# A change to a kernel

A Trainium2 kernel in raw Bass. Each change is traced through the code before it is run; then its result is given, and at the end why.

## The inputs

From the reference program:

~~~python
kernel_name = 'mk_xattn_ffn_d2_seqx_r8_8733a9'
~~~

The reference program's inputs, by name, type and shape:

~~~text
x: float32 [8, 128, 128]
ctx_1024: float32 [8, 128, 128]
L0_xattn_wqg: float32 [128]
L0_xattn_bqg: float32 [128]
L0_xattn_wkg: float32 [128]
L0_xattn_bkg: float32 [128]
L0_xattn_wvg: float32 [128]
L0_xattn_bvg: float32 [128]
L0_xattn_wql: float32 [128]
L0_xattn_bql: float32 [128]
L0_xattn_wkl: float32 [128]
L0_xattn_bkl: float32 [128]
L0_xattn_wvl: float32 [128]
L0_xattn_bvl: float32 [128]
L0_xattn_wp: float32 [128]
L0_xattn_bp: float32 [128]
L0_ffn_sim_matrix: float32 [128, 16]
L0_ffn_gates: float32 [16]
L0_ffn_q_proj: float32 [16, 128, 64]
L0_ffn_k_proj: float32 [16, 128, 64]
L0_ffn_v_proj: float32 [16, 128, 64]
L0_ffn_o_proj: float32 [16, 64, 128]
L1_xattn_Wk: float32 [128, 128]
L1_xattn_bk: float32 [128]
L1_xattn_Wq: float32 [128, 128]
L1_xattn_bq: float32 [128]
L1_xattn_Wc: float32 [128, 128]
L1_xattn_bc: float32 [128]
L1_ffn_Wg: float32 [128, 8]
L1_ffn_W1: float32 [8, 128, 176]
L1_ffn_W2: float32 [8, 128, 176]
L1_ffn_W3: float32 [8, 176, 128]
L1_ffn_Ws1: float32 [128, 352]
L1_ffn_Ws2: float32 [128, 352]
L1_ffn_Ws3: float32 [352, 128]
~~~

## The kernel

This version passes the check below. Parts that the changes do not touch are left out, as marked.

~~~python
import math
from contextlib import ExitStack
import concourse.bass as bass
from concourse import mybir
F32 = mybir.dt.float32
F32R = mybir.dt.float32r
BF16 = mybir.dt.bfloat16
I32 = mybir.dt.int32
U32 = mybir.dt.uint32
ALU = mybir.AluOpType
ACT = mybir.ActivationFunctionType
AX = mybir.AxisListType
NB = 8
T = 128
C = 128
H0, D0 = 4, 32
E0, HD = 16, 64
H1, D1 = 16, 8
E1, HID = 8, 176
HS = 2 * HID
HALF = NB // 2
EPS = 1e-5
NEG = -1e30
RUP = HS + E1 * HID
NSHARED = HS // 128
NROUTED = E1 * HID // 128
NCH = NSHARED + NROUTED + 1
S0_SCALE = C ** -0.5
A_SCALE = HD ** -0.5
S1_SCALE = D1 ** -0.5
Q3 = 4 * NB + 3
NU = 2 * NB
F4 = Q3 + 20
# ... lines 34 to 39 stand in the diff
    a = ap.unsqueeze(axis)
    shape = list(a.shape)
    shape[axis] = n
    return a.to_broadcast(shape)
def build(nc, x_d, ctx_d, ctxT_d, cols_d, rows_d, kv_d, wattn_d, wqkv_d, wo_d, wa_d, wb_d, wdn_d, wg_d, out_d):
    starts, ends = {}, {}
    with ExitStack() as ctx:
        def sb(name, shape, dt=F32):
            t = ctx.enter_context(nc.sbuf_tensor(name, shape, dt))
            ends[name] = nc.sbuf_base
            starts[name] = nc.sbuf_base - math.prod(shape[1:]) * mybir.dt.size(dt)
            return t
        def over(name, shape, dt, under, skip=0):
            at = starts[under] + skip
            assert at + math.prod(shape[1:]) * mybir.dt.size(dt) <= ends[under]
            return nc.alloc_sbuf_tensor_at(name, shape, dt, offset=at)
        def sem(name):
            return ctx.enter_context(nc.semaphore(name))
# ... lines 58 to 71 left out
        wdn = sb("wdn", [128, NCH, C])
        wg = sb("wg", [C, E1])
        ident = sb("ident", [128, 128])
# ... lines 75 to 81 left out
        part8 = sb("part8", [128, E1])
# ... lines 83 to 86 left out
        selw = sb("selw", [128, E1, HID], BF16)
# ... lines 88 to 99 left out
        cm = sb("cm", [C, 2, 2 * HALF])
        cs = sb("cs", [C, 2, 2 * HALF])
        sim2 = sb("sim2", [C, E0])
        simn = sb("simn", [C, E0])
        sgate = sb("sgate", [128, E0])
        lg = sb("lg", [T, NB, E0])
        ga = sb("ga", [T, NB, E0])
        f1 = sb("f1", [T, NB, E0])
        f2 = sb("f2", [T, NB, E0])
        gv = sb("gv", [T, 6, NB])
        best = sb("best", [T, HALF, 8])
        where = sb("where", [T, HALF, 8], U32)
        wheref = sb("wheref", [T, HALF, 2])
        gin = sb("gin", [T, NB, E0])
        gex = sb("gex", [T, NB, E0])
# ... lines 115 to 122 stand in the diff
        qkT = sb("qkT", [HD, 2, 2, T])
        s2 = sb("s2", [T, 2, T])
        mx2 = sb("mx2", [T, NB])
        nmx2 = sb("nmx2", [T, NB])
        den2 = sb("den2", [T, NB])
        rden2 = sb("rden2", [T, NB])
        pn = sb("pn", [T, 2, T])
        pT2 = sb("pT2", [T, 2, T])
        aT = sb("aT", [2 * HD, 2, T])
        m16 = sb("m16", [128, E0])
        mixT = sb("mixT", [2 * HD, E0 // 2, T])
        qf = sb("qf", [T, C])
        qsp = sb("qsp", [T, 16, 4, D1])
        ks = sb("ks", [128, NB, 4, T], F32R)
        qs = sb("qs", [128, NB, 4, T], F32R)
        xn3T = sb("xn3T", [C, T])
        vm = sb("vm", [T, 2, H1, 32])
        ksp = sb("ksp", [T, NB * H1, 4, D1])
        exT = sb("exT", [T, 2, 4, 4 * T])
        negm = sb("negm", [T, 2, 4, 4])
        msp = sb("msp", [T, 4, 32])
        mT = sb("mT", [128, 2, T], F32R)
        ysb = sb("ysb", [128, 4, T])
        ry = sb("ry", [T, H1])
        yq = sb("yq", [T, H1, D1])
        yT = sb("yT", [C, 2, T])
        vT = exT[:, 0, :, :].rearrange("p a n -> p (a n)").rearrange("p (v n) -> p v n", v=2)
        bd = exT[:, 1, :, :].rearrange("p a n -> p (a n)").rearrange("p (f v i n) -> p f v i n", f=2, v=2, i=HALF)
        early = mixT[:, :, :].rearrange("p r t -> p (r t)")
        sc = early[:, 0:512].rearrange("p (f v i e) -> p f v i e", f=2, v=2, i=HALF)
# ... lines 153 to 158 stand in the diff
        walo = over("walo", [C, RUP], F32R, "wa")
        wblo = over("wblo", [C, RUP], F32R, "wb")
        wdlo = over("wdlo", [128, NCH, C], F32R, "wdn")
        wahi = over("wahi", [C, RUP], F32R, "ksp")
        wbhi = over("wbhi", [C, RUP], F32R, "ksp", 4 * RUP)
        wdhi = sb("wdhi", [128, NCH, C], F32R)
        hparts = qs[:, :, :, :].rearrange("p b g t -> p (b g t)").rearrange("p (k n) -> p k n", n=4 * T)
        hhi, hlo = hparts[:, 0:3, :], hparts[:, 3:6, :]
        psum = ctx.enter_context(nc.psum_tensor("psum", [128, 8, 512], F32))
        PB = [psum[:, i, :] for i in (0, 4, 1, 5, 2, 6, 7, 3)]
        score_pair, turned_pair = psum[:, 0:2, :], psum[:, 2:4, :]
        ld_x = [sem(f"ld_x{i}") for i in range(2)]
        ld_ctx = [sem(f"ld_ctx{i}") for i in range(2)]
        ld_vec = sem("ld_vec")
# ... lines 173 to 195 left out
        rb_ready = sem("rb_ready"); hm_ready = sem("hm_ready"); qkv_done = sem("qkv_done")
# ... lines 197 to 199 left out
        mix_ready = sem("mix_ready"); o_ready = sem("o_ready")
        kp_ready = sem("kp_ready"); ksp_ready = sem("ksp_ready"); ksT_ps = sem("ksT_ps"); ks_ready = sem("ks_ready")
        xn3_ready = sem("xn3_ready"); xn3T_ps = sem("xn3T_ps"); xn3T_ready = sem("xn3T_ready")
        qp_ready = sem("qp_ready"); qsp_ready = sem("qsp_ready"); qsT_ps = sem("qsT_ps"); qs_ready = sem("qs_ready")
        vm_ready = sem("vm_ready")
        s3_ready = sem("s3_ready"); mx3_ready = sem("mx3_ready"); msp_ready = sem("msp_ready")
        mT_ps = sem("mT_ps"); mT_ready = sem("mT_ready"); sT_ready = sem("sT_ready"); ex_ready = sem("ex_ready")
        pv_done = sem("pv_done"); y_ready = sem("y_ready"); z_ps = sem("z_ps"); z_used = sem("z_used"); yT_ps = sem("yT_ps")
        yT_ready = sem("yT_ready"); c_ready = sem("c_ready"); x3_stats = sem("x3_stats")
        xn4_ready = sem("xn4_ready"); xn4T_ps = sem("xn4T_ps"); xn4T_ready = sem("xn4T_ready")
        rt_ps = sem("rt_ps"); rt_used = sem("rt_used"); rin_ready = sem("rin_ready"); rex_ready = sem("rex_ready")
        wparts_ready = sem("wparts_ready"); wT_ps = sem("wT_ps"); wT_ready = sem("wT_ready")
        up_ready = sem("up_ready"); gated_ready = sem("gated_ready"); prod_ready = sem("prod_ready")
        hid_ready = sem("hid_ready"); hhi_ready = sem("hhi_ready"); hlo_ready = sem("hlo_ready")
# ... lines 214 to 219 stand in the diff
            return slice(D0 * h, D0 * h + D0)
        def chunk_rows(ch):
            return min(128, RUP - 128 * ch)
        def is_routed(k):
# ... lines 224 to 229 stand in the diff
            return Q3 + 2 * (HALF * hf + HALF - 1) + 10
        def quarter(j):
            return slice(32 * j, 32 * j + 32)
        def score_bank(j):
            return 2 * (j % 2)
        def turned_score_bank(j):
            return 4 + 3 * (j % 2)
        def key_bank(hf):
            return 0 if hf else 5
        def turned_key_bank(b):
            return (6, 7, 7, 3, 7, 3, 7, 3)[b]
        def keys_of(hf):
            return slice(HALF * H1 * hf, HALF * H1 * hf + HALF * H1)
        def query_bank(b):
            return 7 if b < HALF else 6
# ... lines 245 to 251 stand in the diff
            else:
                eng.wait_ge(hid_ready, k + 1)
        block = ctx.enter_context(nc.Block())
        @block.sync
        def _(sp):
            sp.dma_start(xr[:, bs(0), :], x_d[:, bs(0), :]).then_inc(ld_x[0], 16)
            sp.dma_start(cx[:, bs(0), :], ctx_d[:, bs(0), :]).then_inc(ld_ctx[0], 16)
            sp.dma_start(xr[:, bs(1), :], x_d[:, bs(1), :]).then_inc(ld_x[1], 16)
            sp.dma_start(cx[:, bs(1), :], ctx_d[:, bs(1), :]).then_inc(ld_ctx[1], 16)
            sp.dma_start(rowv[:, :], rows_d.partition_broadcast(128)).then_inc(ld_vec, 16)
            sp.dma_start(cxT[:, :], ctxT_d).then_inc(ld_ctxT, 16)
            sp.dma_start(wattn[:, :, :], wattn_d).then_inc(ld_attn, 16)
            sp.dma_start(wqkv[:, :, :], wqkv_d).then_inc(ld_qkv, 16)
            sp.dma_start(wo[:, :, :], wo_d).then_inc(ld_o, 16)
            sp.dma_start(wa[:, :], wa_d).then_inc(ld_up, 16)
            sp.dma_start(wb[:, :], wb_d).then_inc(ld_up, 16)
            sp.dma_start(wg[:, :], wg_d).then_inc(ld_up, 16)
# ... lines 269 to 277 stand in the diff
            steps = [0]
            def link(ins):
                steps[0] += 1
                ins.then_inc(pool_step, 1)
                pool.wait_ge(pool_step, steps[0])
            link(nc.gpsimd.memset(ident[:, :], 0.0))
            nc.gpsimd.affine_select(out=ident[:, :], in_=ident[:, :], compare_op=ALU.not_equal, fill=1.0, base=0,
                                    pattern=[[-1, 128]], channel_multiplier=1).then_inc(c_id, 1)
            nc.gpsimd.memset(m16[:, :], -0.5).then_inc(c_pool, 1)
            nc.gpsimd.iota(orderi[:, :], [[1, E0]], base=0, channel_multiplier=0).then_inc(c_pool, 1)
            def power(dst, src, signal):
                nc.gpsimd.tensor_tensor(dst, src, m16[:, 0:src.shape[1]], ALU.pow).then_inc(signal, 1)
            def rstd_of(n, k, b0, b1):
                pool.wait_ge(ve_ready, n)
                power(rstd[:, k, b0:b1], ve[:, k, b0:b1], rstd_ready)
# ... lines 293 to 297 left out
            link(nc.gpsimd.memset(causal[:, :], 0.0))
# ... lines 299 to 306 left out
            nc.gpsimd.memset(wparts[:, :, :], 0.0).then_inc(zeroed, 1)
            nc.gpsimd.memset(msp[:, :, :], 0.0).then_inc(zeroed, 1)
            link(nc.gpsimd.memset(vm[:, :, :, :], 0.0))
            link(nc.gpsimd.memset(vm[:, :, :, D1:D1 + 1], 1.0))
# ... lines 311 to 321 left out
            def split_weights(ch):
                n = chunk_rows(ch)
                c = slice(128 * ch, 128 * ch + n)
                pool.wait_ge(whi_ready, ch + 1)
                low_part(walo[:, c], wa[:, c], wahi[:, c])
                low_part(wblo[:, c], wb[:, c], wbhi[:, c])
                low_part(wdlo[0:n, ch, :], wdn[0:n, ch, :], wdhi[0:n, ch, :]).then_inc(wlo_ready, 1)
            for b in range(NB):
# ... lines 330 to 333 left out
                if b < NCH // 2:
# ... lines 335 to 340 left out
            def split_hidden(k):
                n = chunk_rows(k % NCH)
# ... lines 343 to 345 left out
                low_part(hlo[0:n, k % 3, :], hid[0:n, k % 2, :], hhi[0:n, k % 3, :]).then_inc(hlo_ready, 1)
            for s in range(Q3, LAST):
# ... lines 348 to 352 left out
                for hf in range(2):
                    if s == tail(hf):
# ... lines 355 to 358 left out
        def _(act):
            act.dma_start(colsim[:, :], cols_d).then_inc(ld_vec, 16)
            for h in range(H0):
                act.dma_start(kv[head_rows(h), :, :].rearrange("p v e -> p (v e)"), kv_d[h, :].partition_broadcast(D0)).then_inc(ld_vec, 16)
# ... lines 363 to 371 left out
            def take_xn2T(hf):
                act.wait_ge(xn2T_ps, hf + 1)
                nc.scalar.activation(xn2T[:, bs(hf), :].rearrange("p b t -> p (b t)"), PB[6 + hf][:, :], ACT.Copy).then_inc(xn2T_ready, 1)
# ... lines 375 to 377 left out
            def take_rwT(hf):
                act.wait_ge(rwT_ps, hf + 1)
                nc.scalar.activation(rwT[:, bs(hf), :].rearrange("p b t -> p (b t)"), PB[7 if hf else 2][:, 0:256].bitcast(BF16), ACT.Copy).then_inc(rwT_ready, 1)
            def high_keys(hf):
                act.wait_ge(kp_ready, hf + 1)
                nc.scalar.activation(ksp[:, keys_of(hf), 0:4:2, :].bitcast(F32R), bc(PB[key_bank(hf)][:, :].rearrange("p (h d) -> p h d", d=D1), 2, 2),
                                     ACT.Copy).then_inc(khi_ready, 1)
            def repeat_low_keys(hf):
                act.wait_ge(klo_ready, hf + 1)
                nc.scalar.activation(ksp[:, keys_of(hf), 3, :], ksp[:, keys_of(hf), 1, :], ACT.Copy).then_inc(ksp_ready, 1)
            def take_ks(b):
                act.wait_ge(ksT_ps, b + 1)
                nc.scalar.activation(ks[:, b, :, :].rearrange("p g t -> p (g t)"), PB[turned_key_bank(b)][:, :], ACT.Copy).then_inc(ks_ready, 1)
# ... lines 391 to 396 left out
            nc.scalar.activation(identb[:, :], ident[:, :], ACT.Copy)
            nc.scalar.activation(sel[:, :, :], bc(part16[:, :], 2, 128), ACT.Copy).then_inc(c_sel, 1)
# ... lines 399 to 408 left out
            def wide_marks():
                nc.scalar.activation(sel2[:, :, :, :].rearrange("p r j d -> p (r j) d"), bc(part16[:, :], 2, HD), ACT.Copy)
                nc.scalar.activation(selw[:, :, :], bc(part8[:, :], 2, HID), ACT.Copy).then_inc(c_sel, 1)
                nc.scalar.activation(sel4[:, :, :], bc(part4[:, :], 2, 128), ACT.Copy).then_inc(c_sel, 1)
            def take_qkv(b):
                act.wait_ge(qkv_done, 4 * b + 4)
# ... lines 415 to 417 left out
                nc.scalar.activation(qk[:, b % 2, :], bank[:, 0:2 * HD], ACT.Copy)
                nc.scalar.activation(v2[:, b % 2, :, :], bc(bank[:, 2 * HD:3 * HD], 1, 2), ACT.Copy).then_inc(qk_ready, 1)
            def take_qkT(b):
# ... lines 421 to 423 left out
                nc.scalar.activation(qkT[:, b % 2, :, :].rearrange("p a t -> p (a t)"), PB[1][0:HD, 0:2 * T], ACT.Copy).then_inc(qkT_ready, 1)
# ... lines 425 to 431 left out
            def take_pT(b):
# ... lines 433 to 435 left out
                nc.scalar.activation(pT2[:, b % 2, :], PB[3][:, 0:T], ACT.Copy).then_inc(pT2_ready, 1)
            def take_aT(b):
# ... lines 438 to 440 left out
                nc.scalar.activation(aT[:, b % 2, :], PB[3][:, 0:T], ACT.Copy).then_inc(aT_ready, 1)
            def take_xn3T(b):
# ... lines 443 to 445 left out
                nc.scalar.activation(xn3T[:, :], PB[query_bank(b)][:, 0:T], ACT.Copy).then_inc(xn3T_ready, 1)
            def take_qs(b):
                act.wait_ge(qsT_ps, b + 1)
                nc.scalar.activation(qs[:, b, :, :].rearrange("p g t -> p (g t)"), PB[query_bank(b)][:, :], ACT.Copy).then_inc(qs_ready, 1)
# ... lines 450 to 455 left out
            def take_mT(b):
# ... lines 457 to 459 left out
                nc.scalar.activation(mT[:, b % 2, :], PB[1][:, 0:T], ACT.Copy).then_inc(mT_ready, 1)
            def take_y(b):
# ... lines 462 to 464 left out
                nc.scalar.activation(ysb[:, :, :].rearrange("p g t -> p (g t)"), PB[3][:, :], ACT.Copy).then_inc(y_ready, 1)
            def take_yT(b):
# ... lines 467 to 469 left out
                nc.scalar.activation(yT[:, b % 2, :], PB[1][:, T:2 * T], ACT.Copy).then_inc(yT_ready, 1)
            def take_x3(b):
                act.wait_ge(x3_stats, b + 1)
                nc.scalar.activation(xr[:, b, :], PB[5][:, 0:C], ACT.Copy).then_inc(x3_ready, 1)
            def take_xn4T(hf):
                act.wait_ge(xn4T_ps, hf + 1)
                nc.scalar.activation(xn4T[:, 512 * hf:512 * hf + 512], PB[router_bank(hf)][:, :], ACT.Copy).then_inc(xn4T_ready, 1)
                act.wait_ge(xn4T_ready, hf + 1)
                nc.scalar.activation(x4hi[:, 512 * hf:512 * hf + 512], xn4T[:, 512 * hf:512 * hf + 512], ACT.Copy).then_inc(x4hi_ready, 1)
            def high_weights(ch):
                n = chunk_rows(ch)
                c = slice(128 * ch, 128 * ch + n)
                if ch == 0:
                    act.wait_ge(ld_up, 48)
                    act.wait_ge(ld_dn, 32)
                    act.wait_ge(ksT_ps, NB)
                nc.scalar.activation(wahi[:, c], wa[:, c], ACT.Copy)
                nc.scalar.activation(wbhi[:, c], wb[:, c], ACT.Copy)
                nc.scalar.activation(wdhi[0:n, ch, :], wdn[0:n, ch, :], ACT.Copy).then_inc(whi_ready, 1)
            def high_hidden(k):
                n = chunk_rows(k % NCH)
                act.wait_ge(hid_ready, k + 1)
                if k >= 3:
                    act.wait_ge(down_done, k - 2)
                nc.scalar.activation(hhi[0:n, k % 3, :], hid[0:n, k % 2, :], ACT.Copy).then_inc(hhi_ready, 1)
            def router_exp(hf):
# ... lines 496 to 503 stand in the diff
                    b_read(act, k - 2)
                n = chunk_rows(k % NCH)
                nc.scalar.activation(gated[0:n, k % 2, :], PB[0 if k % 2 == 0 else 2][0:n, :], ACT.Silu).then_inc(gated_ready, 1)
            def result(hf):
                act.wait_ge(down_done, NCH * (hf + 1))
                nc.scalar.activation(outT[:, hf, :], PB[5 if hf else 6][:, :], ACT.Copy).then_inc(out_ready, 1)
            for s in range(LAST):
                if s - F4 in (NCH + 3, 2 * NCH + 3):
                    result(0 if s - F4 == NCH + 3 else 1)
                if s < 2:
                    take_ks(6 + s)
                if s == 2:
                    wide_marks()
                if s == 5:
# ... lines 518 to 548 left out
                for hf in range(2):
                    if s == tail(hf):
                        take_xn4T(hf)
                    if s == tail(hf) + 2:
# ... lines 553 to 555 left out
                if 0 <= s - W4 < NCH:
                    high_weights(s - W4)
                if 0 <= s - F4 < 2 * NCH:
                    silu(s - F4)
                if 0 <= s - F4 - 1 < 2 * NCH:
                    high_hidden(s - F4 - 1)
        @block.vector
        def _(dve):
            steps = [0]
            def link(ins):
                steps[0] += 1
                ins.then_inc(dve_step, 1)
                dve.wait_ge(dve_step, steps[0])
            V = nc.vector
            def stats(k, b0, b1):
                for b in range(b0, b1):
                    ins = V.bn_stats(st[:, k, b, :], xr[:, b, :])
                link(ins)
                spread_of(k, b0, b1)
            def spread_of(k, b0, b1):
                for b in range(b0, b1):
                    ins = V.bn_aggr(mv[:, k, b, :], st[:, k, b, :])
                link(ins)
                V.tensor_scalar(ve[:, k, b0:b1], mv[:, k, b0:b1, 1], EPS, None, ALU.add).then_inc(ve_ready, 1)
            def normalise(dst, k, b0, b1, n, signal):
                dve.wait_ge(rstd_ready, n)
                for b in range(b0, b1):
                    ins = V.tensor_scalar(dst[:, b, :], xr[:, b, :], mv[:, k, b, 0:1], rstd[:, k, b:b + 1],
                                          ALU.subtract, ALU.mult)
                ins.then_inc(signal, 1)
            def eight_best(e):
                for i in range(HALF):
                    ins = V.max(best[:, i, :], lg[:, i, 0:e])
                link(ins)
            def places(e):
                for i in range(HALF):
                    ins = V.max_index(where[:, i, :], best[:, i, :], lg[:, i, 0:e])
                link(ins)
                link(V.tensor_copy(wheref[:, :, :], where[:, :, 0:2]))
            def two_best(e):
                a, b = f1[:, 0:HALF, 0:e], f2[:, 0:HALF, 0:e]
                V.tensor_tensor(a, bc(wheref[:, :, 0], 2, e), bc(order[:, 0:e], 1, HALF), ALU.is_equal)
                link(V.tensor_tensor(b, bc(wheref[:, :, 1], 2, e), bc(order[:, 0:e], 1, HALF), ALU.is_equal))
                link(V.tensor_tensor(a, a, b, ALU.add))
            def weigh(e, n, mask):
                p = rw[:, 0:n, 0:e]
# ... lines 602 to 608 stand in the diff
                    part = into[:, b0:b0 + n, j * e:j * e + e]
                    ins = V.tensor_copy(part, p)
                    if j < 2:
                        link(ins)
                        link(V.tensor_tensor(p, p, part, ALU.subtract))
                return ins
            def prepare():
                dve.wait_ge(ld_vec, 16 * 6)
                dve.wait_ge(c_ones, 1)
                V.tensor_scalar(wp2[:, :], cols[:, WP:WP + 1], 2.0, None, ALU.mult)
                V.tensor_scalar(rows[:, R_BQ, :], rows[:, R_BQ, :], S1_SCALE, None, ALU.mult)
                V.tensor_scalar(kb[:, 0, :], kv[:, 1, :], float(T), None, ALU.mult)
                V.tensor_scalar(kb[:, 1, :], kv[:, 3, :], float(T), None, ALU.mult)
                V.tensor_tensor(sim2[:, :], sim, sim, ALU.mult).then_inc(sim2_ready, 1)
            def marks():
                dve.wait_ge(c_id, 1)
                V.tensor_reduce(part16[:, :], ident[:, 0:3 * E0].rearrange("p (m e) -> p e m", m=3), AX.X, ALU.add)
                V.tensor_reduce(part8[:, :], ident[:, 0:3 * E1].rearrange("p (m e) -> p e m", m=3), AX.X, ALU.add)
                V.tensor_reduce(part4[:, :], ident[:, :].rearrange("p (j a g) -> p g j a", j=4, a=8)[:, :, :, 0:2], AX.XY, ALU.add).then_inc(c_part, 1)
# ... lines 628 to 630 left out
            def gate_levels():
                dve.wait_ge(egate_ready, 1)
                link(V.tensor_scalar(sgate[:, :], sgate[:, :], 1.0, None, ALU.add))
                V.reciprocal(sgate[:, :], sgate[:, :])
            def key_terms(hf):
                dve.wait_ge(k1_ready, hf + 1)
                for v in range(2):
                    ins = V.tensor_tensor(kw[:, hf, v, :, :], PB[1 + 2 * hf][:, 0:HALF * D0].rearrange("p (b e) -> p b e", e=D0),
                                          bc(kv[:, 2 * v, :], 1, HALF), ALU.mult)
                ins.then_inc(k1_used, 1)
                dve.wait_ge(k1_used, hf + 1)
                for v in range(2):
                    ins = V.tensor_tensor(kw[:, hf, v, :, :], kw[:, hf, v, :, :], bc(kb[:, v, :], 1, HALF), ALU.add)
                link(ins)
                for v, q in enumerate((BQG, BQL)):
                    V.tensor_scalar(kw[:, hf, v, :, :], kw[:, hf, v, :, :], cols[:, q:q + 1], None, ALU.mult)
            def channel_scores(hf, step):
                w = sc[:, hf, :, :, :].rearrange("p v i e -> p (v i) e")
                if step == 0:
# ... lines 650 to 653 left out
                    for v in range(2):
                        V.tensor_tensor(sc[:, hf, v, :, :], qk_sum, bc(kv[:, 2 * v, :], 1, HALF), ALU.mult)
                    for v in range(2):
                        ins = V.tensor_tensor(sc2[:, hf, v, :, :], bc(q_sum, 2, D0), bc(kv[:, 2 * v + 1, :], 1, HALF), ALU.mult)
                    ins.then_inc(s_used, 1)
                if step == 1:
                    dve.wait_ge(s_used, hf + 1)
                    link(V.tensor_tensor(sc[:, hf, :, :, :], sc[:, hf, :, :, :], sc2[:, hf, :, :, :], ALU.add))
                    for v, q in enumerate((WQG, WQL)):
                        ins = V.scalar_tensor_tensor(out=sc[:, hf, v, :, :], in0=sc[:, hf, v, :, :], scalar=cols[:, q:q + 1],
                                                     in1=kw[:, hf, v, :, :], op0=ALU.mult, op1=ALU.add)
                    link(ins)
                if step == 2:
                    link(V.tensor_reduce(cm[:, hf, :], w, AX.X, ALU.max))
                    V.tensor_tensor(w, w, bc(cm[:, hf, :], 2, D0), ALU.subtract).then_inc(sc_ready, 1)
# ... lines 669 to 672 left out
            def channel_softmax(hf):
# ... lines 674 to 677 left out
                link(V.tensor_reduce(cs[:, hf, :], e, AX.X, ALU.add))
                link(V.reciprocal(cs[:, hf, :], cs[:, hf, :]))
                link(V.scalar_tensor_tensor(out=w, in0=e, scalar=wp2[:, 0:1], in1=bc(cs[:, hf, :], 2, D0), op0=ALU.mult, op1=ALU.mult))
# ... lines 681 to 692 left out
            def norms(hf):
                n = hn[:, bs(hf)]
                link(V.tensor_tensor(n, rstd[:, 1, bs(hf)], rstd[:, 1, bs(hf)], ALU.mult))
                link(V.scalar_tensor_tensor(out=n, in0=n, scalar=float(C), in1=mv[:, 1, bs(hf), 1], op0=ALU.mult, op1=ALU.mult))
                V.tensor_scalar(n, n, 1e-24, None, ALU.max).then_inc(hn_ready, 1)
            def gate(hf, step):
                l, g0, mark = lg[:, 0:HALF, :], best[:, :, 0], f1[:, 0:HALF, :]
                if step == 0:
                    dve.wait_ge(lg_ps, hf + 1)
                    dve.wait_ge(rhn_ready, hf + 1)
                    V.tensor_tensor(l, PB[5 if hf else 1][:, 0:HALF * E0].rearrange("p (b e) -> p b e", e=E0),
                                    bc(rhn[:, bs(hf)], 2, E0), ALU.mult).then_inc(lg_used, 1)
                    dve.wait_ge(lg_used, hf + 1)
                    link(V.tensor_tensor(l, l, bc(sgate[:, :], 1, HALF), ALU.subtract))
                    eight_best(E0)
                    link(V.tensor_scalar(gv[:, 5, 0:HALF], g0, 0.0, None, ALU.max))
                    V.scalar_tensor_tensor(out=gin[:, 0:HALF, :], in0=l, scalar=0.0, in1=bc(gv[:, 5, 0:HALF], 2, E0),
                                           op0=ALU.max, op1=ALU.subtract).then_inc(gin_ready, 1)
                if step == 1:
                    places(E0)
                if step == 2:
                    two_best(E0)
                if step == 3:
                    link(V.scalar_tensor_tensor(out=mark, in0=bc(g0, 2, E0), scalar=0.0, in1=mark, op0=ALU.is_le, op1=ALU.mult))
# ... lines 717 to 723 stand in the diff
            V.memset(ones[:, :], 1.0).then_inc(c_ones, 1)
            dve.wait_ge(ld_x[0], 16)
            stats(0, 0, HALF)
            dve.wait_ge(c_pool, 2)
            V.tensor_copy(order[:, :], orderi[:, :])
            marks()
            normalise(xna, 0, 0, HALF, 1, xn1_ready)
            dve.wait_ge(ld_x[1], 16)
            stats(0, HALF, NB)
            prepare()
            key_terms(0)
            sim_norm()
            for step in range(3):
                channel_scores(0, step)
# ... lines 738 to 748 left out
            V.tensor_tensor(simn[:, :], sim, sim2[:, :], ALU.mult).then_inc(simn_ready, 1)
# ... lines 750 to 752 left out
            for step in range(6):
                gate(0, step)
            def scale_hidden(i):
                b, q = i // 4, i % 4
                dve.wait_ge(rb_ready, i + 1)
                if i >= 8:
                    dve.wait_ge(qkv_done, i - 7)
                V.tensor_tensor(hm[:, b % 2, 4 * q:4 * q + 4, :], bc(xn2T[:, b, :], 1, 4),
                                PB[4 if i % 2 == 0 else 6][:, :].rearrange("p (e t) -> p e t", e=4), ALU.mult).then_inc(hm_ready, 1)
            def split(src, dst, hi, lo):
                s4 = bc(src[:, :].rearrange("p (h d) -> p h d", d=D1), 2, 2)
                link(V.tensor_copy(dst[:, :, hi, :].bitcast(F32R), s4))
                return V.tensor_tensor(dst[:, :, lo, :], s4, dst[:, :, hi, :], ALU.subtract)
            def split_q(b):
# ... lines 767 to 769 left out
                link(V.scalar_tensor_tensor(out=qf[:, :], in0=PB[query_bank(b)][:, 0:C], scalar=S1_SCALE, in1=rows[:, R_BQ, :],
                                            op0=ALU.mult, op1=ALU.add))
                split(qf, qsp, slice(0, 2), slice(2, 4)).then_inc(qsp_ready, 1)
            def softmax2_max(b):
# ... lines 774 to 777 left out
                V.tensor_scalar(nmx2[:, b:b + 1], mx2[:, b:b + 1], -A_SCALE, None, ALU.mult).then_inc(nmx_ready, 1)
            def softmax2_norm(b):
                dve.wait_ge(p2_ready, b + 1)
                link(V.reciprocal(rden2[:, b:b + 1], den2[:, b:b + 1]))
                V.tensor_scalar(pn[:, b % 2, :], pn[:, b % 2, :], rden2[:, b:b + 1], None, ALU.mult).then_inc(pn_ready, 1)
            def mix(b, i):
# ... lines 784 to 787 left out
                V.tensor_tensor(mixT[:, 4 * i:4 * i + 4, :], bc(aT[:, b % 2, :], 1, 4),
                                PB[5][:, :].rearrange("p (r t) -> p r t", r=4), ALU.mult).then_inc(mix_ready, 1)
# ... lines 790 to 801 left out
            def split_m(b):
# ... lines 803 to 807 left out
                link(V.tensor_copy(msp[:, :, 0:4].bitcast(F32R), negm[:, b % 2, :, :]))
                V.tensor_tensor(msp[:, :, 4:8], negm[:, b % 2, :, :], msp[:, :, 0:4], ALU.subtract).then_inc(msp_ready, 1)
            def divide(b):
                dve.wait_ge(z_ps, b + 1)
                bank = PB[3][:, :].rearrange("p (h c) -> p h c", c=32)
                link(V.reciprocal(ry[:, :], bank[:, :, D1]))
                if b >= 1:
                    dve.wait_ge(yT_ps, b)
                V.tensor_tensor(yq[:, :, :], bank[:, :, 0:D1], bc(ry[:, :], 2, D1), ALU.mult).then_inc(z_used, 1)
            def after_attention(b):
                dve.wait_ge(c_ready, b + 1)
                V.bn_stats(st[:, 3, b, :], PB[5][:, 0:C]).then_inc(x3_stats, 1)
                dve.wait_ge(x3_stats, b + 1)
                spread_of(3, b, b + 1)
            def route(hf, step):
                if step == 0:
                    dve.wait_ge(rt_ps, hf + 1)
                    V.tensor_copy(lg[:, 0:HALF, 0:E1], PB[router_bank(hf)][:, 0:HALF * E1].rearrange("p (b e) -> p b e", e=E1)).then_inc(rt_used, 1)
                    dve.wait_ge(rt_used, hf + 1)
                    eight_best(E1)
                    V.tensor_tensor(gin[:, 0:HALF, 0:E1], lg[:, 0:HALF, 0:E1], bc(best[:, :, 0], 2, E1), ALU.subtract).then_inc(rin_ready, 1)
                if step == 1:
                    places(E1)
                if step == 2:
                    two_best(E1)
# ... lines 833 to 842 stand in the diff
                bank = PB[7 if k % 2 == 0 else 1][0:n, :]
                dve.wait_ge(gated_ready, k + 1)
                if k >= 2:
                    dve.wait_ge(hlo_ready, k - 1)
                if not is_routed(k):
                    V.tensor_tensor(hid[0:n, k % 2, :], gated[0:n, k % 2, :], bank, ALU.mult).then_inc(hid_ready, 1)
# ... lines 849 to 855 stand in the diff
                dve.wait_ge(down_done, k - 2)
                dve.wait_ge(hlo_ready, k)
                V.tensor_tensor(hlo[0:n, k % 3, :], hid[0:n, k % 2, :], hhi[0:n, k % 3, :].bitcast(F32), ALU.subtract).then_inc(hlo_ready, 1)
            scale_hidden(0)
            scale_hidden(1)
            dve.wait_ge(c_pool, 3)
            for s in range(LAST):
                for b in reversed(range(NB)):
                    if s == 4 * b + 7:
                        softmax2_max(b)
                    if s == 4 * b + 8:
                        softmax2_norm(b)
                    if s == 4 * b + 11:
                        mix(b, 0)
                    if s == 4 * b + 12:
# ... lines 871 to 901 left out
                for hf in range(2):
                    if 0 <= s - tail(hf) - 1 < 3:
                        route(hf, s - tail(hf) - 1)
                    if 0 <= s - tail(hf) - 4 < 2:
                        route_weights(hf, s - tail(hf) - 4)
                if 0 <= s - F4 < 2 * NCH:
                    hidden(s - F4)
                if ON_POOL <= s - F4 - 1 < 2 * NCH:
                    low_hidden(s - F4 - 1)
        @block.tensor
        def _(pe):
            mm = nc.tensor.matmul
            tr = nc.tensor.transpose
# ... lines 915 to 932 left out
            def add_rows(bank, r):
                pe.wait_ge(ld_vec, 16 * 6)
                pe.wait_ge(c_id, 1)
                mm(bank[:, :], ident[:, :], bc(rows[:, r, :], 1, HALF), start=True, stop=False)
# ... lines 937 to 946 left out
            def turn_keys(b):
# ... lines 948 to 956 left out
                for g in range(4):
                    heads = ksp[:, H1 * b + 4 * g:H1 * b + 4 * g + 4, :, :].rearrange("p j a d -> p (j a d)")
                    last = tr(PB[turned_key_bank(b)][:, T * g:T * g + T], heads, ident[:, :])
# ... lines 960 to 968 left out
            def turn_x2(hf):
                pe.wait_ge(ks_ready, 7 if hf else 1)
                pe.wait_ge(xn2_ready, hf + 1)
                for i in range(HALF):
                    last = tr(PB[6 + hf][:, T * i:T * i + T], xnb[:, HALF * hf + i, :], ident[:, :])
# ... lines 974 to 983 left out
            def turn_rw(hf):
# ... lines 985 to 989 left out
                for i in range(HALF):
                    last = tr(PB[7 if hf else 2][:, 0:256].bitcast(BF16)[:, T * i:T * i + T], parts[:, HALF * hf + i, :], identb[:, :])
# ... lines 992 to 1027 left out
            def project(i):
# ... lines 1029 to 1038 left out
                last.then_inc(qkv_done, 1)
            def turn_qk(b):
# ... lines 1041 to 1045 left out
                tr(PB[1][0:HD, 0:T], qk[:, b % 2, 0:HD], ident[:, :])
                tr(PB[1][0:HD, T:2 * T], qk[:, b % 2, HD:2 * HD], ident[:, :]).then_inc(qkT_ps, 1)
# ... lines 1048 to 1050 left out
            def turn_p(b):
# ... lines 1052 to 1056 left out
                tr(PB[3][:, 0:T], pn[:, b % 2, :], ident[:, :]).then_inc(pT2_ps, 1)
# ... lines 1058 to 1080 left out
            def turn_x3(b):
# ... lines 1082 to 1088 left out
                tr(PB[query_bank(b)][:, 0:T], xna[:, b, :], ident[:, :]).then_inc(xn3T_ps, 1)
# ... lines 1090 to 1092 left out
            def turn_q(b):
                pe.wait_ge(qsp_ready, b + 1)
                for g in range(4):
                    last = tr(PB[query_bank(b)][:, T * g:T * g + T], qsp[:, 4 * g:4 * g + 4, :, :].rearrange("p j a d -> p (j a d)"), ident[:, :])
# ... lines 1097 to 1109 left out
            def turn_m(b):
# ... lines 1111 to 1115 left out
                tr(PB[1][:, 0:T], msp[:, :, :].rearrange("p j c -> p (j c)"), ident[:, :]).then_inc(mT_ps, 1)
# ... lines 1117 to 1143 left out
            def turn_y(b):
                pe.wait_ge(y_ready, b + 1)
                for g in range(4):
                    last = tr(PB[3][:, T * g:T * g + T], ysb[:, g, :], ident[:, :])
                last.then_inc(z_ps, 1)
            def turn_divided(b):
# ... lines 1150 to 1152 left out
                tr(PB[1][:, T:2 * T], yq[:, :, :].rearrange("p h d -> p (h d)"), ident[:, :]).then_inc(yT_ps, 1)
            def bring_x(b):
# ... lines 1155 to 1159 left out
                mm(PB[5][:, 0:C], ident[:, :], xr[:, b, :], start=True, stop=False)
# ... lines 1161 to 1163 left out
            def turn_x4(hf):
                if hf:
                    pe.wait_ge(x3_ready, NB)
                else:
                    pe.wait_ge(qs_ready, NB)
                pe.wait_ge(xn4_ready, HALF * hf + HALF)
                for i in range(HALF):
                    last = tr(PB[router_bank(hf)][:, T * i:T * i + T], xnb[:, HALF * hf + i, :], ident[:, :])
                last.then_inc(xn4T_ps, 1)
            def router(hf):
                pe.wait_ge(xn4T_ready, hf + 1)
                if hf == 0:
                    pe.wait_ge(ld_up, 48)
                for i in range(HALF):
                    b = HALF * hf + i
                    last = mm(PB[router_bank(hf)][:, E1 * i:E1 * i + E1], xn4T[:, T * b:T * b + T], wg[:, :], start=True, stop=True)
# ... lines 1180 to 1185 stand in the diff
                last.then_inc(wT_ps, 1)
            def up(k):
                hf, ch = k // NCH, k % NCH
                n = chunk_rows(ch)
                c0 = 128 * ch
                cols4 = slice(512 * hf, 512 * hf + 512)
                def three(bank, hi, lo):
                    for j, (w, x) in enumerate(((hi, x4hi), (hi, x4lo), (lo, x4hi))):
                        last = mm(bank[0:n, :], w[:, c0:c0 + n], x[:, cols4], start=(j == 0), stop=(j == 2))
                    return last
                if k < 2:
                    pe.wait_ge(mx3_ready, NU)
                    pe.wait_ge(ex_ready, NU)
                    if k == 1:
                        pe.wait_ge(mT_ready, NB)
                        pe.wait_ge(yT_ready, NB)
                else:
                    pe.wait_ge(gated_ready, k - 1)
                    b_read(pe, k - 2)
                pe.wait_ge(x4lo_ready, hf + 1)
                if hf == 0:
# ... lines 1207 to 1219 stand in the diff
            def down(k):
                hf, ch = k // NCH, k % NCH
# ... lines 1222 to 1229 stand in the diff
                    last = mm(bank[:, :], w[0:n, ch, :], h[0:n, k % 3, :], start=(ch == 0 and j == 0), stop=(ch == NCH - 1 and j == 2))
                last.then_inc(down_done, 1)
                if ch == 0:
                    pe.wait_ge(x3_ready, HALF * (hf + 1))
                    for i in range(HALF):
                        mm(bank[:, T * i:T * i + T], xr[:, HALF * hf + i, :], ident[:, :], start=False, stop=False)
            spread(0)
            spread(1)
            for s in range(LAST):
                if s < 2:
                    turn_keys(6 + s)
                if s == 2:
                    attend_channels(1)
                if s == 5:
# ... lines 1244 to 1289 left out
                for hf in range(2):
                    if s == tail(hf):
                        turn_x4(hf)
                    if s == tail(hf) + 1:
# ... lines 1294 to 1296 left out
                if 0 <= s - F4 < 2 * NCH:
                    up(s - F4)
                if 0 <= s - F4 - 3 < 2 * NCH:
                    down(s - F4 - 3)
def kernel(**inputs):
# ... lines 1302 to 1309 left out
    laid = {
# ... lines 1311 to 1313 left out
        "cols": np.stack([a[xa + n] for n in ("wqg", "bqg", "wql", "bql", "wvg", "bvg", "wvl", "bvl", "wp")] + list(a[fa + "sim_matrix"].T), axis=1),
        "rows": np.concatenate([a[xa + "bp"], a[xb + "bc"], a[xb + "bk"], a[xb + "bq"], a[fa + "gates"]]),
# ... lines 1316 to 1319 left out
        "wa": np.concatenate([a[fb + "Ws1"][:, :first], a[fb + "W1"].transpose(1, 0, 2).reshape(C, E1 * HID), a[fb + "Ws1"][:, first:]], axis=1),
        "wb": np.concatenate([a[fb + "Ws2"][:, :first], a[fb + "W2"].transpose(1, 0, 2).reshape(C, E1 * HID), a[fb + "Ws2"][:, first:]], axis=1),
        "wdn": np.concatenate([a[fb + "Ws3"][:first], a[fb + "W3"].reshape(E1 * HID, C), a[fb + "Ws3"][first:]], axis=0),
# ... lines 1323 to 1326 left out
    for name, v in laid.items():
        v = np.ascontiguousarray(v)
        arrays[f"{name}_dram"] = v
        args.append(nc.dram_tensor(f"{name}_dram", v.shape, mybir.dt.from_np(v.dtype), kind="ExternalInput").ap())
    out = nc.dram_tensor("out_dram", (C, NB * T), F32, kind="ExternalOutput").ap()
# ... lines 1332 to 1334 left out
~~~

## The check

Each version is built for the chip and then run in the instruction-level simulator with its race detector on. The run must end, and the outputs must be finite and agree with the reference within bounds. A version can fail by a data race, a semaphore race, a deadlock, NaN or inf, wrong values, a read of memory that it has not written, or a refusal by the build. The simulator fills memory that was never written with NaN and refuses most reads of bytes that still belong to an earlier tile.

## Change 1, to the kernel above

~~~diff
--- before.py
+++ after.py
@@ -34,6 +34,7 @@
 W4 = 14
 LAST = F4 + 2 * NCH + 4
 ON_POOL = 2 * NCH - 2
+BY_PE = 3
 WQG, BQG, WQL, BQL, WVG, BVG, WVL, BVL, WP = range(9)
 R_BP, R_BC, R_BK, R_BQ = range(4)
 def bc(ap, axis, n):
@@ -115,8 +116,8 @@
         rw = sb("rw", [T, NB, E0])
         parts = sb("parts", [T, NB, 128], BF16)
         rwT = sb("rwT", [128, NB, T], BF16)
-        wparts = sb("wparts", [T, NB, 128], BF16)
-        wT = sb("wT", [128, NB * T], BF16)
+        wparts = sb("wparts", [T, HALF, 128], BF16)
+        wT = sb("wT", [128, HALF * T], BF16)
         hm = sb("hm", [C, 2, E0, T])
         qk = sb("qk", [T, 2, 2 * HD])
         v2 = sb("v2", [T, 2, 2, HD])
@@ -153,6 +154,10 @@
         sc2 = early[:, 512:1024].rearrange("p (f v i e) -> p f v i e", f=2, v=2, i=HALF)
         ff = hm[:, :, :, :].rearrange("p a e t -> p (a e t)").rearrange("p (k n) -> p k n", n=4 * T)
         gated, hid = ff[:, 0:2, :], ff[:, 2:4, :]
+        ww = ff[:, 4:8, :]
+        ww_d = nc.dram_tensor("ww_rows", (2 * E1, HALF * T), F32, kind="Internal").ap()
+        wwT = sb("wwT", [E1 * HALF, 2, T])
+        rww = sb("rww", [T, E1, HALF])
         outT = xna[:, :, :].rearrange("p b c -> p (b c)").rearrange("p (h n) -> p h n", h=2)
         x4hi = over("x4hi", [C, NB * T], F32R, "wqkv")
         x4lo = over("x4lo", [C, NB * T], F32R, "wqkv", 4 * NB * T)
@@ -214,6 +219,8 @@
         x4hi_ready = sem("x4hi_ready"); x4lo_ready = sem("x4lo_ready")
         whi_ready = sem("whi_ready"); wlo_ready = sem("wlo_ready"); down_done = sem("down_done")
         out_ready = sem("out_ready"); stored = sem("stored")
+        ww_ready = sem("ww_ready"); wwT_ps = sem("wwT_ps"); wwT_ready = sem("wwT_ready"); ww_stored = sem("ww_stored")
+        ld_ww = [sem(f"ld_ww{i}") for i in range(4)]
         def bs(hf):
             return slice(HALF * hf, HALF * hf + HALF)
         def head_rows(h):
@@ -224,6 +231,14 @@
             return NSHARED <= k % NCH < NSHARED + NROUTED
         def n_routed(k):
             return NROUTED * (k // NCH) + min(max(k % NCH + 1 - NSHARED, 0), NROUTED)
+        def experts_of(r):
+            u = 128 * ((r - 1) % NROUTED)
+            while u < 128 * ((r - 1) % NROUTED) + 128:
+                n = min(HID - u % HID, 128 - u % 128)
+                yield u // HID, u % 128, n
+                u += n
+        def ww_loaded(r):
+            return 16 * sum(len(list(experts_of(i))) for i in range(BY_PE + 1, r + 1) if i % 4 == r % 4)
         def routed_chunk(r):
             return (r - 1) // NROUTED * NCH + NSHARED + (r - 1) % NROUTED
         def tail(hf):
@@ -245,7 +260,7 @@
         def router_bank(hf):
             return 5 if hf else 6
         def weights_in(hf):
-            return tail(hf) + 6 + 3 * hf
+            return tail(hf) + 6
         def b_read(eng, k):
             if is_routed(k):
                 eng.wait_ge(prod_ready, n_routed(k))
@@ -269,9 +284,30 @@
             full = RUP // 128
             sp.dma_start(wdn[:, 0:full, :], wdn_d[0:full * 128, :].rearrange("(k p) c -> p k c", p=128)).then_inc(ld_dn, 16)
             sp.dma_start(wdn[0:RUP - full * 128, full, :], wdn_d[full * 128:RUP, :]).then_inc(ld_dn, 16)
-            for hf in range(2):
+            def store_ww(hf):
+                sp.wait_ge(wwT_ready, hf + 1)
+                sp.dma_start(ww_d[E1 * hf:E1 * hf + E1, :].rearrange("e (b t) -> (e b) t", t=T), wwT[:, hf, :]).then_inc(ww_stored, 16)
+                sp.wait_ge(ww_stored, 16 * (hf + 1))
+            def load_ww(r):
+                if r > BY_PE + 4:
+                    sp.wait_ge(hid_ready, routed_chunk(r - 4) + 1)
+                else:
+                    sp.wait_ge(qkv_done, 4 * NB)
+                for e, p, n in experts_of(r):
+                    sp.dma_start(ww[p:p + n, r % 4, :], ww_d[E1 * ((r - 1) // NROUTED) + e, :].partition_broadcast(n)).then_inc(ld_ww[r % 4], 16)
+            def store_out(hf):
                 sp.wait_ge(out_ready, hf + 1)
                 sp.dma_start(out_d[:, 512 * hf:512 * hf + 512], outT[:, hf, :]).then_inc(stored, 16)
+            store_ww(0)
+            for r in range(BY_PE + 1, NROUTED + 1):
+                load_ww(r)
+            store_ww(1)
+            for r in range(NROUTED + 1, NROUTED + 5):
+                load_ww(r)
+            store_out(0)
+            for r in range(NROUTED + 5, 2 * NROUTED + 1):
+                load_ww(r)
+            store_out(1)
             sp.wait_ge(stored, 32)
         @block.gpsimd
         def _(pool):
@@ -496,8 +532,11 @@
                 act.wait_ge(rin_ready, hf + 1)
                 nc.scalar.activation(gex[:, 0:HALF, 0:E1], gin[:, 0:HALF, 0:E1], ACT.Exp).then_inc(rex_ready, 1)
             def take_wT(hf):
-                act.wait_ge(wT_ps, hf + 1)
-                nc.scalar.activation(wT[:, 512 * hf:512 * hf + 512], PB[router_bank(hf)][:, 0:256].bitcast(BF16), ACT.Copy).then_inc(wT_ready, 1)
+                act.wait_ge(wwT_ps, hf + 1)
+                nc.scalar.activation(wwT[:, hf, :], PB[router_bank(hf)][0:E1 * HALF, 256:256 + T], ACT.Copy).then_inc(wwT_ready, 1)
+                if hf == 0:
+                    act.wait_ge(wT_ps, 1)
+                    nc.scalar.activation(wT[:, :], PB[router_bank(hf)][:, 0:256].bitcast(BF16), ACT.Copy).then_inc(wT_ready, 1)
             def silu(k):
                 act.wait_ge(up_ready, k + 1)
                 if k >= 2:
@@ -602,7 +641,7 @@
                 link(V.tensor_tensor(p, gex[:, 0:n, 0:e], mask, ALU.mult))
                 link(V.tensor_reduce(gv[:, 4, 0:n], p, AX.X, ALU.add))
                 link(V.reciprocal(gv[:, 5, 0:n], gv[:, 4, 0:n]))
-                link(V.tensor_tensor(p, p, bc(gv[:, 5, 0:n], 2, e), ALU.mult))
+                return V.tensor_tensor(p, p, bc(gv[:, 5, 0:n], 2, e), ALU.mult)
             def three_parts(e, n, into, b0):
                 p = rw[:, 0:n, 0:e]
                 for j in range(3):
@@ -717,7 +756,7 @@
                     link(V.scalar_tensor_tensor(out=f2[:, 0:HALF, :], in0=l, scalar=0.0, in1=mark, op0=ALU.is_gt, op1=ALU.max))
                 if step == 4:
                     dve.wait_ge(gex_ready, hf + 1)
-                    weigh(E0, HALF, f2[:, 0:HALF, :])
+                    link(weigh(E0, HALF, f2[:, 0:HALF, :]))
                 if step == 5:
                     dve.wait_ge(zeroed, 2)
                     three_parts(E0, HALF, parts, HALF * hf).then_inc(parts_ready, 1)
@@ -833,10 +872,14 @@
             def route_weights(hf, step):
                 if step == 0:
                     dve.wait_ge(rex_ready, hf + 1)
-                    weigh(E1, HALF, f1[:, 0:HALF, 0:E1])
-                if step == 1:
+                    link(weigh(E1, HALF, f1[:, 0:HALF, 0:E1]))
+                    if hf:
+                        dve.wait_ge(wwT_ps, 1)
+                    V.tensor_copy(rww[:, :, :].rearrange("p e b -> p b e"), rw[:, 0:HALF, 0:E1]).then_inc(ww_ready, 1)
+                if step == 1 and hf == 0:
+                    dve.wait_ge(ww_ready, 1)
                     dve.wait_ge(zeroed, 3)
-                    three_parts(E1, HALF, wparts, HALF * hf).then_inc(wparts_ready, 1)
+                    three_parts(E1, HALF, wparts, 0).then_inc(wparts_ready, 1)
             def hidden(k):
                 ch = k % NCH
                 n = chunk_rows(ch)
@@ -849,7 +892,12 @@
                     return
                 V.tensor_tensor(hid[:, k % 2, :], gated[:, k % 2, :], bank, ALU.mult).then_inc(prod_ready, 1)
                 dve.wait_ge(prod_ready, n_routed(k))
-                V.tensor_tensor(hid[:, k % 2, :], hid[:, k % 2, :], PB[3 if n_routed(k) % 2 == 1 else 4][:, :], ALU.mult).then_inc(hid_ready, 1)
+                if n_routed(k) <= BY_PE:
+                    weights = PB[3 if n_routed(k) % 2 == 1 else 4][:, :]
+                else:
+                    dve.wait_ge(ld_ww[n_routed(k) % 4], ww_loaded(n_routed(k)))
+                    weights = ww[:, n_routed(k) % 4, :]
+                V.tensor_tensor(hid[:, k % 2, :], hid[:, k % 2, :], weights, ALU.mult).then_inc(hid_ready, 1)
             def low_hidden(k):
                 n = chunk_rows(k % NCH)
                 dve.wait_ge(hhi_ready, k + 1)
@@ -1180,6 +1228,10 @@
                 last.then_inc(rt_ps, 1)
             def turn_w(hf):
                 pe.wait_ge(rt_used, hf + 1)
+                pe.wait_ge(ww_ready, hf + 1)
+                tr(PB[router_bank(hf)][0:E1 * HALF, 256:256 + T], rww[:, :, :].rearrange("p e b -> p (e b)"), ident[:, :]).then_inc(wwT_ps, 1)
+                if hf:
+                    return
                 pe.wait_ge(wparts_ready, hf + 1)
                 for i in range(HALF):
                     last = tr(PB[router_bank(hf)][:, 0:256].bitcast(BF16)[:, T * i:T * i + T], wparts[:, HALF * hf + i, :], identb[:, :])
@@ -1207,13 +1259,13 @@
                     pe.wait_ge(wlo_ready, ch + 1)
                 three(PB[0 if k % 2 == 0 else 2], wahi, walo)
                 last = three(PB[7 if k % 2 == 0 else 1], wbhi, wblo)
-                if is_routed(k):
+                if is_routed(k) and n_routed(k) <= BY_PE:
                     r = n_routed(k)
                     if r == 1:
                         pe.wait_ge(z_used, NB)
                     if r >= 3:
                         pe.wait_ge(hid_ready, routed_chunk(r - 2) + 1)
-                    pe.wait_ge(wT_ready, hf + 1)
+                    pe.wait_ge(wT_ready, 1)
                     last = mm(PB[3 if r % 2 == 1 else 4][:, :], selw[:, :, :].rearrange("p e j -> p (e j)")[:, c0 - 128 * NSHARED:c0 - 128 * NSHARED + 128],
                               wT[:, 512 * hf:512 * hf + 512], start=True, stop=True)
                 last.then_inc(up_ready, 1)
@@ -1222,8 +1274,10 @@
                 n = chunk_rows(ch)
                 bank = PB[5 if hf else 6]
                 pe.wait_ge(hhi_ready, k + 1)
-                if ch == 0:
-                    pe.wait_ge(wT_ready, hf + 1)
+                if k == 0:
+                    pe.wait_ge(wT_ready, 1)
+                if k == NCH:
+                    pe.wait_ge(wwT_ready, 2)
                 for j, (w, h) in enumerate(((wdhi, hhi), (wdlo, hhi), (wdhi, hlo))):
                     if j == 2:
                         pe.wait_ge(hlo_ready, k + 1)
~~~

### Trace

1. Hunks in order.
 - BY_PE=3.
 - wparts and wT halved.
 - ww = ff slots 4..7 (hm's second half), DRAM ww_d (16,512), wwT [32,2,128], rww [128,8,4].
 - Eight semaphores, plus experts_of and ww_loaded.
 - weights_in loses its 3*hf.
 - SP queue: store_ww, load_ww, store_out.
 - take_wT: ScalarE reads router_bank(hf)[0:32, 256:384], then cols 0:256 for hf=0.
 - weigh returns its last instruction unlinked; gate links it.
 - route_weights copies rw to rww, inc ww_ready; parts only for hf=0.
 - hidden: weights from PSUM for r<=3, from ww afterwards.
 - turn_w: extra fp32 transpose into cols 256:384.
 - up: weight matmul only for r<=3.
 - down: waits wT_ready 1 and wwT_ready 2.

2. Constants: RUP = 352+1408 = 1760, NSHARED 2, NROUTED 11, NCH 14, Q3 35, F4 55, tail(0)=51, tail(1)=59, weights_in = 57 and 65.

3. Space. wparts and wT each drop from 2048 to 1024 bytes per partition. wwT adds 1024 and rww adds 128. Net is -896 bytes, so SBUF shrinks.

4. ww slots. hm is 2*16*128 = 4096 fp32, eight slots of 512. Slots 4..7 are hm[:,1]. Could a load overwrite hm while projections still read it? For r<=7, `sp.wait_ge(qkv_done, 4 * NB)` waits for 32, the full project count (`4 * b + 4` for b=7). gated and hid use slots 0..3, so nothing overlaps.

5. Expert rows. r=4: u=384..511; expert 2 covers 352..527, so one DMA with p=0, n=128. r=5: u=512..639; expert 2 gives n=16 at p=0, expert 3 gives n=112 at p=16. r=11: u=1280..1407, expert 7 starts at 1232, so one DMA. All 128 partitions are written. DMA start partitions are not tied to engine quadrants.

6. Counts. ld_ww[0] for r=4 reaches 16; DVE waits ww_loaded(4)=16. r=8 is issued only after `hid_ready, routed_chunk(4)+1`, i.e. 6, which DVE reaches after it has read slot 0. Several DMAs of one r share a semaphore, but the wait is on their full sum, and no later r is in flight on it. No intermediate value is trusted.

7. DRAM. The store writes ww_d rows 8hf..8hf+7 as (e b) by t. rww transposed puts e*4+b on the partition, so the layouts agree. SP waits `ww_stored, 16 * (hf + 1)` before the loads, which is the completion ordering that DMAs need.

8. Is there a cycle on SP? load_ww(11) needs hid_ready of r=7 (k=8, s=63). store_ww(1) needs wwT_ready 2, produced around s=65 from rww of s=63. load_ww(12..15) need hid of r=8..11, up to k=12 (s=67). r=12 is used at k=16 (s=71). store_out(0) needs out_ready 1, issued at s=72 after down(13) at s=71. load_ww(16) needs hid of k=16 and is used at k=20, s=75. Neither result(0) nor down(13) depends on r=16. No cycle appears in these lines. The last load, r=22, needs hid of r=18 only.

9. rw and rww hazards. weigh's final multiply is linked by both callers, so the copy to rww reads finished data. three_parts modifies rw in place; `dve.wait_ge(ww_ready, 1)` puts it after the rww copy. For hf=1 the rww overwrite waits wwT_ps 1, so PE has finished reading. Closed.

10. Wait change in up and down. Weight matmuls occur only for r=1..3, all hf=0, so wT cols 0:512 suffice. down(0) writes PB[6] from k=0; router_bank(0) is 6. It waits wT_ready 1, and ScalarE performs the wwT copy before the wT copy. The completion of both reads precedes that increment in the strict-FIFO engine. down(14) writes PB[5] after wwT_ready 2, and router_bank(1) is 5. Both covered.

11. New transpose operands: in [128,32] fp32, output 32 partitions of 128 fp32 columns, ident fp32. Legal, 512 bytes inside one bank. The old logits in cols 0:32 were consumed before `rt_used`.

12. Now bank 6 within turn_w(0). PE order is: wait rt_used 1, wait ww_ready 1, `tr(...[0:E1 * HALF, 256:256 + T], ...).then_inc(wwT_ps, 1)`, wait wparts_ready 1, then four bf16 transposes into `PB[router_bank(hf)][:, 0:256]`. ScalarE: `act.wait_ge(wwT_ps, hf + 1)`, then reads PB[6][0:32, 256:384], inc wwT_ready. What orders that read before the bf16 transposes? PE waits no wwT_ready in turn_w; its only wwT_ready wait is in down at k==NCH.

13. Could wparts_ready imply it indirectly? DVE increments it in route_weights(0,1) at s=56, whose waits are ww_ready 1 (its own), zeroed 3 and its links. It never waits on wwT_ready. The wwT_ps transpose that starts the ScalarE read is issued on PE; if turn_w sits at weights_in(0)=57 (the call line is left out), wparts_ready is probably already 1. PE then runs the four transposes directly behind the first, just as wwT_ps releases ScalarE. Placement does not matter to the missing edge.

14. Do disjoint columns save it? The bf16 transposes cover all 128 partitions, quadrant 0 included, in bytes 0..1023. The read covers partitions 0..31, bytes 1024..1535 of the same 2 KiB bank. The Trainium skill, on PSUM, states that a TensorE write and a ScalarE read of one bank and quadrant collide even at disjoint columns, and that guards belong on bank and quadrant. The byte ranges do not help.

15. Does the hf=1 path repeat it? turn_w(1) returns after its one transpose, and the next writer of bank 5 is down(14), guarded by wwT_ready 2. Only hf=0 is exposed.

16. Weighing. Slots, DRAM round trip, counts and queue order hold. The one fault is the unordered pair on bank 6: ScalarE's wwT copy against PE's four wT transposes. No semaphore separates them on any schedule, and the timing makes overlap likely. The values could come out right if collisions were ignored, but a race check with bank conflicts should report it first. The forecast is a PSUM bank conflict.

Verdict before the run: it fails with a data race (chance of passing: 12 in 100).

### Result

The version failed with a data race.

~~~text
PsumBankConflict: PSUM bank conflict (core 0): Activation READ(psum) and the earlier PE WRITE(psum) both use PSUM bank 7, partitions 0-31, and nothing orders them: the earlier instruction is PE instruction #1254 and engine Activation is only synchronized with PE instructions through #1250.
Prior Instruction I-3696 :  PE Matmult out=[dt.bfloat16@psum_set+7552:[[8192, 128], [1, 128]]] in=[dt.bfloat16@identb_set:[[128, 128], [1, 128]], dt.bfloat16@wparts_set+384:[[512, 128], [1, 128]]] start_tensor_calc=True stop_tensor_calc=True is_transpose=True tile_size=(128, 128) tile_position=(0, 0)  update:S[wT_ps]++1
Current Instruction I-779 : ACT Activation wait:S[wwT_ps]>=1 out=[dt.float32@wwT_set:[[256, 32], [1, 128]]] in=[dt.float32@psum_set+3840:[[4096, 32], [1, 128]], 0, 1, 0] func=ActivationFunctionType.Copy  update:S[wwT_ready]++1
~~~

## Trying a fix

Steps 12 to 14 found this fault. PSUM bank 7 is PB[6]: element 3840 is its column 256, read by I-779 into wwT, and I-3696 is the fourth bf16 transpose. A repair must make PE wait for wwT_ready before those transposes.

~~~diff
--- before.py
+++ after.py
@@ -1233,4 +1233,5 @@
                 if hf:
                     return
+                pe.wait_ge(wwT_ready, 1)
                 pe.wait_ge(wparts_ready, hf + 1)
                 for i in range(HALF):
~~~

The wait orders all four transposes after ScalarE's read. That read needs only wwT_ps, already signalled, so take_wT itself closes no cycle. Its call is left out, but up(2) already waits for wT_ready before signalling silu(2), so it likely stands before silu(2). The second wwT_ready increment follows a later PE transpose, so the count is sound. The main risk is a second fault in the DRAM round trip that this one hid. Chance of passing: 82 in 100.

The patched version passed the check.

The run confirms that the added `pe.wait_ge(wwT_ready, 1)` closes the reported pair; the patched version was not run on a chip. It cures the fault and gives up PE's freedom to run the four transposes before ScalarE's copy ends. "A repair must make PE wait" is too strong: ScalarE waiting for `wT_ps` before that copy would order the pair too. The forecast guessed at the left-out call of `take_wT`.

## Why change 1 failed

The deciding rule is in the message and on the Trainium skill's PSUM page: TensorE and ScalarE may not touch one bank and 32-partition quadrant together, even at disjoint columns. Before the change `take_wT` held one ScalarE read of that bank, already behind `wT_ps`. A chip would be harmed when the accesses overlap: that page gives a `PSUM_COLLISION` error and wrong read data. The overlap itself was not run on a chip.

The trace in hindsight. The forecast was right, and steps 12 to 14 decided it.

The bank numbers in steps 12, 15 and 16 are indices into `PB`, as `router_bank` returns them: "bank 6" is `PB[6]`, psum bank 7 in the message, and "bank 5" is `PB[5]`, psum bank 6.

Step 13's place of `turn_w` at 57 rested on a left-out call line, as it said, and the missing edge does not need it.

The patched version keeps the slots, DRAM round trip, load counts and SP queue order, so the simulator pass supports the closures in steps 4 to 10. It also agrees with step 15, that the second half had no such pair.

To carry over. When a result is put into a PSUM bank that is already in use, check that every access to that bank and quadrant by one engine is ordered before or after every access there by another engine, reads and disjoint columns included.
